# A change to a kernel

A Trainium2 kernel in raw Bass. Each change is traced through the code before it is run; then its result is given, and at the end why.

## The inputs

The reference program's inputs, by name, type and shape:

~~~text
x: float32 [6250, 256]
src: int32 [100000]
dst: int32 [100000]
L0_gnn_W_w: float32 [256, 256]
L0_gnn_W_b: float32 [256]
L0_gnn_a_w: float32 [512]
L0_gnn_a_b: float32 [1]
L0_mix_Wq: float32 [256, 256]
L0_mix_bq: float32 [256]
L0_mix_Wk: float32 [256, 256]
L0_mix_bk: float32 [256]
L0_mix_Wv: float32 [256, 256]
L0_mix_bv: float32 [256]
L0_mix_Wo: float32 [256, 256]
L0_mix_bo: float32 [256]
L0_mix_W1: float32 [256, 1024]
L0_mix_b1: float32 [1024]
L0_mix_W2: float32 [1024, 256]
L0_mix_b2: float32 [256]
L0_mix_ln1_g: float32 [256]
L0_mix_ln1_b: float32 [256]
L0_mix_ln2_g: float32 [256]
L0_mix_ln2_b: float32 [256]
L0_ffn_router_w1: float32 [256, 128]
L0_ffn_router_b1: float32 [128]
L0_ffn_router_w2: float32 [128, 6]
L0_ffn_router_b2: float32 [6]
L0_ffn_expert_w1: float32 [6, 256, 256]
L0_ffn_expert_b1: float32 [6, 256]
L0_ffn_expert_w2: float32 [6, 256, 256]
L0_ffn_expert_b2: float32 [6, 256]
L0_ffn_expert_w3: float32 [6, 256, 256]
L0_ffn_expert_b3: float32 [6, 256]
~~~

## The kernel

This version passes the check below. Parts that the changes do not touch are left out, as marked.

~~~python
import concourse.bass as bass
from concourse import mybir
from contextlib import ExitStack
F32 = mybir.dt.float32
I32 = mybir.dt.int32
U32 = mybir.dt.uint32
ALU = mybir.AluOpType
ACT = mybir.ActivationFunctionType
AX = mybir.AxisListType
N, D, E = 6250, 256, 100000
R = 125
RW = R + 1
# ... lines 13 to 23 left out
FF, RH, NX = 1024, 128, 6
# ... lines 25 to 35 left out
MR = 256
MT = (2 * N - NX) // MR + NX
REG = -(-N // MR) * MR
ROWS = NX * REG + MR
MW = D + NX + 2
RB6 = 6
# ... lines 42 to 44 left out
    it, per, j = step
# ... lines 46 to 54 left out
    for it in range(2):
# ... lines 56 to 60 left out
    for it in range(NC // 2 - 1, NC // 2 + 1):
# ... lines 62 to 64 left out
    def step(it, h, slot, now=True):
# ... lines 66 to 82 left out
def gps_kernel(nc, x, src, dst, gW, gWb, ga, gab, Wq, bq, Wk, bk, Wv, bv, Wo, bo, W1, b1, W2, b2,
# ... lines 84 to 86 left out
    moe_rows = nc.dram_tensor("moe_rows", [ROWS, MW], F32, kind="Internal").ap()
    slots = nc.dram_tensor("sorted_slots", [SLOTS, 2], I32, kind="Internal").ap()
    with ExitStack() as ctx:
        def sb(name, shape, dt=F32):
            return ctx.enter_context(nc.sbuf_tensor(name, shape, dt))
        def sem(name):
            return ctx.enter_context(nc.semaphore(name))
        bank = [ctx.enter_context(nc.psum_tensor(f"bank{i}", [128, 512], F32)) for i in range(8)]
# ... lines 95 to 115 left out
            def take(*shape):
                n = 1
                for s in shape:
                    n *= s
                a = area[:, place[0]:place[0] + n]
                place[0] += n
                assert place[0] <= AREA, place[0]
                if len(shape) == 2:
                    a = a.rearrange("p (a b) -> p a b", a=shape[0])
                if len(shape) == 3:
                    a = a.rearrange("p (a b c) -> p a b c", a=shape[0], b=shape[1])
                return a
            take.place = place
            return take
        take = carve(0)
# ... lines 131 to 171 left out
        def norm_in(dve, c, k, bias):
            mine = m_ln[k]
            dve.wait_ge(mine, at(c, 4, 1))
            nc.vector.tensor_tensor(y1[0:R, k, :, :], y1[0:R, k, :, :], bias[0:R, :].unsqueeze(1).to_broadcast([R, 2, D]), ALU.add).then_inc(mine, 1)
# ... lines 176 to 197 left out
        def root(act, c, k):
            act.wait_ge(m_va[k], at(c, 1, 1))
            wait(act, m_x1 if k == 0 else m_y, at(c))
            nc.scalar.activation(lv[0:R, k, :], mv[0:R, k, :, 1], ACT.Ln, bias=eps[0:R, :]).then_inc(m_lv[k], 1)
            act.wait_ge(m_lv[k], at(c, 1, 1))
            nc.scalar.activation(rs[0:R, k, :], lv[0:R, k, :], ACT.Exp, scale=-0.5).then_inc(m_rs[k], 1)
        def rows(t):
            return xn[:, bass.ds(t, 1), :].rearrange("p a b -> p (a b)")
# ... lines 206 to 300 left out
        with nc.Block() as block:
            @block.sync
            def _(sp):
                last = E - (L - 1) * COLS
                for arr, to in ((src, srci), (dst, dsti)):
                    for a, b in ((0, 112), (112, L - 1)):
                        sp.dma_start(to[a:b, :], arr[a * COLS:b * COLS].rearrange("(p c) -> p c", c=COLS)).then_inc(edges_in, 16)
                    sp.dma_start(to[L - 1:L, 0:last], arr[(L - 1) * COLS:E].rearrange("(p c) -> p c", p=1)).then_inc(edges_in, 16)
                for i in range(NC):
                    sp.dma_start(xn[:, 2 * i:2 * i + 2, :],
                                 x[CH * i:CH * (i + 1), :].rearrange("(t p) d -> p t d", p=R)).then_inc(x_in, 16)
                with sp.Fori(0, NC) as it:
                    for j in range(2):
                        t = (it, 2, j)
                        sp.wait_ge(p_row, at(t, 1, 1))
                        sp.dma_start(table[bass.ds(at(t, R), R), :], whs[0:R, j, :]).then_inc(p_out[j], 16)
                for j in range(2):
                    sp.wait_ge(p_out[j], 16 * NC)
                def store(c, j):
                    sp.wait_ge(m_x1, at(c, 1, 1))
                    sp.dma_start(x1_rows[bass.ds(at(c, R), R), :], x1[0:R, j, :, :].rearrange("p t d -> p (t d)")).then_inc(x1_out[j], 16)
                attention(lambda: None, lambda c, j, left: store(c, j), sp)
                for j in range(2):
                    sp.wait_ge(x1_out[j], 16 * (NC // 2 + 1 - j))
            @block.gpsimd
            def _(g):
                empty = area[:, 0:2 * SLOTS // 128].rearrange("p (s k) -> p s k", k=2)
                g.iota(empty[:, :, 0:1].bitcast(I32), pattern=[[1, SLOTS // 128], [0, 1]], base=0, channel_multiplier=SPREAD).then_inc(const_step, 1)
# ... lines 329 to 331 left out
                g.iota(iota_row[:, :], pattern=[[1, RW]], base=0, channel_multiplier=0, allow_small_or_imprecise_dtypes=True)
                g.iota(iota_blk[:, :], pattern=[[1, NT]], base=0, channel_multiplier=0, allow_small_or_imprecise_dtypes=True)
                g.iota(iota_g[:, :], pattern=[[1, NG]], base=0, channel_multiplier=0, allow_small_or_imprecise_dtypes=True)
                g.iota(iota8[:, :], pattern=[[1, 8]], base=0, channel_multiplier=0, allow_small_or_imprecise_dtypes=True)
# ... lines 336 to 338 left out
                g.affine_select(out=ident[:, :], in_=ident[:, :], compare_op=ALU.not_equal, fill=1.0, base=0,
                                pattern=[[-1, 128]], channel_multiplier=1)
                g.wait_ge(prefilled, 16)
                g.affine_select(out=tri, in_=ones[:, :], compare_op=ALU.is_gt, fill=0.0, base=0,
                                pattern=[[1, 128]], channel_multiplier=-1)
                heads = diag_mask.rearrange("p (h e) -> p h e", h=4)
                g.affine_select(out=heads, in_=ones[:, :].rearrange("p (h e) -> p h e", h=4), compare_op=ALU.is_ge,
                                fill=0.0, base=0, pattern=[[-HD, 4], [0, HD]], channel_multiplier=1).then_inc(const_step, 1)
                g.wait_ge(const_step, 5)
                g.affine_select(out=heads, in_=heads, compare_op=ALU.is_ge, fill=0.0, base=HD - 1,
# ... lines 349 to 359 left out
                def scatter(it, first):
                    for s in range(2):
# ... lines 362 to 365 left out
                        g.tensor_copy(stage_pos[:, s, :], posi[:, bass.ds(col, STAGE)])
                        g.tensor_copy(stage_pay[:, s, :, :], pay[:, bass.ds(col, STAGE), :]).then_inc(staged, 1)
                        g.wait_ge(staged, it * 2 + s + 1)
                        hold(g)
                        for c in range(STAGE):
                            g.indirect_dma_start(out=slots, out_offset=bass.IndirectOffsetOnAxis(ap=stage_pos[:, s, c:c + 1], axis=0),
# ... lines 372 to 379 left out
            def _(dve):
# ... lines 381 to 404 left out
                with dve.Fori(0, NT // FEW) as a:
# ... lines 406 to 410 left out
                    V.tensor_copy(tot[:, bass.ds(a * FEW, FEW)], few_tots).then_inc(count_step, 1)
# ... lines 412 to 428 left out
                def scan(b, j):
                    dve.wait_ge(mask_ready, at(b, 1, 1))
                    wait(dve, placed, at(b, 1, -1))
                    V.tensor_tensor_scan(cums[j % 2], onesl, masks[j % 5], off[:, bass.ds(at(b), 1)], ALU.mult, ALU.add).then_inc(scanned, 1)
# ... lines 433 to 450 left out
                with dve.Fori(0, NT) as t:
                    V.bn_stats(sts[:, bass.ds(t, 1), :].rearrange("p a b -> p (a b)"),
                               xn[:, bass.ds(t, 1), :].rearrange("p a b -> p (a b)")).then_inc(ln_step, 1)
# ... lines 454 to 465 left out
                def normalise(t, j):
                    wait(dve, p_tp, at(t, 1, -1))
                    V.tensor_scalar(xs[0:R, 0, j, :], rows(at(t)), mvs[:, bass.ds(at(t), 1), 0], rstd_all[:, bass.ds(at(t), 1)],
                                    ALU.subtract, ALU.mult).then_inc(xn_ready, 1)
                def proj(t, j):
# ... lines 471 to 485 left out
                    V.tensor_copy(fd[:, bass.ds(at(t), 1)], whs[0:R, j, D:D + 1])
                    V.tensor_copy(fr[:, bass.ds(at(t), 1)], fr_one[0:R, j:j + 1]).then_inc(p_wh, 1)
# ... lines 488 to 532 left out
                def prepare(c, j):
                    for r in range(2):
                        t = at(c, 2, r)
                        last_p = V.tensor_scalar(xs[0:R, j, r, :], rows(t), mvs[:, bass.ds(t, 1), 0], rstd_all[:, bass.ds(t, 1)],
# ... lines 537 to 554 left out
            def _(act):
                A = nc.scalar
# ... lines 557 to 561 left out
                for a, b in ((0, per // 2), (per // 2, per)):
                    act.dma_start(moe_rows.rearrange("(p r) c -> p r c", p=128)[:, a:b, :],
                                  blank.unsqueeze(1).to_broadcast([128, b - a, MW])).then_inc(blanked, 16)
                act.wait_ge(count_step, 3 * NT // FEW)
                def mask(it, h):
                    for j in range(2):
                        b = (it, SOME, h + j)
                        wait(act, mask_ready, at(b, 1, -1))
                        A.activation(dists[j % 2], blk, ACT.Abs, bias=iota_blk[:, bass.ds(at(b), 1)], scale=-1.0).then_inc(mask_dist, 1)
                    for j in range(2):
# ... lines 572 to 574 left out
                        A.activation(masks[(h + j) % 5], dists[j % 2], ACT.Relu, bias=ones[:, 0:1], scale=-1.0).then_inc(mask_ready, 1)
# ... lines 576 to 581 left out
                A.activation(rstd_all[:, :], mvs[:, :, 1], ACT.Sqrt, bias=eps[0:R, :]).then_inc(sd_ready, 1)
                A.preload_act_table_set("natural_log_exp_and_others")
                def proj(t, j):
                    act.wait_ge(p_tp, at(t, 1, 1))
                    wait(act, p_wk, at(t, 1, -1))
                    A.copy(xnT[:, j, :, 0:R], bank[j][:, 0:2 * R].rearrange("p (k n) -> p k n", k=2)).then_inc(p_tc, 1)
                def keys(t, j):
                    act.wait_ge(p_kb, at(t, 1, 1))
                    wait(act, p_kv, at(t, 1, -1))
                    A.activation(ke[0:R, j, :], kb[0:R, j, :], ACT.Exp)
                    A.activation(kr[0:R, j, :], kb[0:R, j, :], ACT.Relu).then_inc(p_ke, 1)
# ... lines 593 to 601 left out
                def attend_in(c, j):
                    act.wait_ge(m_xt, at(c, 1, 1))
                    wait(act, m_q, at(c, 1, -1))
                    A.copy(xnT[:, j, :, :], bank[XB][:, 0:2 * CH].rearrange("p (k n) -> p k n", k=2)).then_inc(m_xc, 1)
                def attend_q(c, j):
                    act.wait_ge(m_q, at(c, 1, 1))
                    wait(act, m_phi, at(c))
                    for m in range(2):
                        A.activation(qe[:, m, :], bank[QB][:, m * CH:(m + 1) * CH], ACT.Exp, bias=bias_q[:, m:m + 1])
                    for m in range(2):
                        last = A.activation(qr[:, m, :], bank[QB][:, m * CH:(m + 1) * CH], ACT.Relu, bias=bias_q[:, m:m + 1])
                    last.then_inc(m_qa, 1)
                def denominators(c):
                    act.wait_ge(m_nd, at(c, 1, 1))
                    wait(act, m_o, at(c))
                    A.activation(att, bank[DEN][:, 0:2 * CH].rearrange("p (m n) -> p m n", m=2), ACT.Identity,
                                 bias=small[:, :]).then_inc(m_den, 1)
# ... lines 619 to 719 left out
        take = carve(graph)
# ... lines 721 to 754 left out
        with nc.Block() as block:
            @block.sync
            def _(sp):
                def load(s, j):
                    if j % 2 == 0:
                        wait(sp, a_s, at(s, 1, 2 - RG))
                        sp.dma_start(payi[:, j % RG:j % RG + 2, :, :].rearrange("p g t k -> p g (t k)"),
                                     slots[bass.ds(at(s, GS), 2 * GS), :].rearrange("(g p t) k -> p g (t k)", g=2, t=GT)).then_inc(pay_in[j % RG // 2], 16)
                def load_x1(c, j):
                    wait(sp, m_ln[1], at(c, 4, -7))
                    sp.dma_start(x1[0:R, j, :, :].rearrange("p t d -> p (t d)"), x1_rows[bass.ds(at(c, R), R), :]).then_inc(x1_in[j], 16)
# ... lines 766 to 770 left out
                together(sp, [(0, load)], feed)
            @block.gpsimd
            def _(g):
                last_node = g.to_reg(N - 1)
                def gather(s, j):
# ... lines 776 to 779 left out
                    for t in range(GT):
                        g.indirect_dma_start(out=gath[:, j % RG, t, :], out_offset=None, in_=table,
                                             in_offset=bass.IndirectOffsetOnAxis(ap=payi[:, j % RG, t, 0:1], axis=0),
# ... lines 783 to 785 left out
            def _(dve):
# ... lines 787 to 790 left out
                blocks = [dve.alloc_register(f"block{i}") for i in range(4)]
                def block_of(j):
                    return dve.snap(blocks[j % 4], min_val=0, max_val=NT - 1)
# ... lines 794 to 807 left out
                def group_peak(s, j):
# ... lines 809 to 811 left out
                    dve.reg_load(blocks[j % 4], group_block[0:1, bass.ds(at(s), 1)])
# ... lines 813 to 815 left out
                    V.tensor_copy(frm[0:R, b, 0:1], fr[:, bass.ds(r, 1)])
                def row_score(s, j):
# ... lines 818 to 820 left out
                    V.tensor_tensor(gt[0:R, b:b + 1], gmax[0:R, b:b + 1], fr_c[:, bass.ds(r, 1)], ALU.add).then_inc(d_m, 1)
# ... lines 822 to 825 left out
                def new_max(s, j):
# ... lines 827 to 830 left out
                    V.tensor_tensor(frm[0:R, b, 1:2], gl[0:R, b:b + 1], mrun[0:R, bass.ds(r, 1)], ALU.max).then_inc(d_m, 1)
                def old_less_new(s, j):
# ... lines 833 to 836 left out
                    V.tensor_tensor(gd[0:R, b:b + 1], mrun[0:R, bass.ds(r, 1)], frm[0:R, b, 1:2], ALU.subtract).then_inc(d_m, 1)
                def keep_max(s, j):
# ... lines 839 to 842 left out
                    V.tensor_copy(mrun[0:R, bass.ds(r, 1)], frm[0:R, b, 1:2]).then_inc(d_frm, 1)
# ... lines 844 to 862 left out
                def gather_up(s, j):
# ... lines 864 to 868 left out
                    row = acc[:, bass.ds(r, 1), :].rearrange("p a b -> p (a b)")
# ... lines 870 to 876 left out
                def feed_norm(c, j):
                    norm_out(dve, c, 1, y1[0:R, 1, :, :], g2, be2).then_inc(m_y, 1)
                    dve.wait_ge(m_y, at(c, 1, 1))
                    both_rows = xn[:, bass.ds(at(c, 2), 2), :]
# ... lines 881 to 892 left out
            def _(act):
                A = nc.scalar
                A.preload_act_table_set("natural_log_exp_and_others")
                def spread(s, j):
# ... lines 897 to 899 left out
                    A.activation(hot[0:R, b, :], bank[XT[j % 2]][0:R, :], ACT.Sign).then_inc(a_hot, 1)
                def rescale(s, j):
# ... lines 902 to 904 left out
                    A.activation(alpha[0:R, j % 5:j % 5 + 1], gd[0:R, b:b + 1], ACT.Exp).then_inc(a_alpha, 1)
                def apart(s, j):
# ... lines 907 to 909 left out
                    for t in range(GT):
                        last = A.activation(dist[:, b, t, :], iota_row[:, :], ACT.Abs, bias=payr[:, j % RG, t, 1:2], scale=-1.0)
                    last.then_inc(a_dist, 1)
                def weigh(s, j):
# ... lines 914 to 917 left out
                    for t in range(GT):
                        last = A.activation(sm[:, b, t, :], dist[:, b, t, :], ACT.Exp, bias=e4[:, b, t:t + 1], scale=-10000.0)
                    last.then_inc(a_s, 1)
                def feed_in(c, j):
                    act.wait_ge(m_t1, at(c, 1, 1))
                    wait(act, m_h, at(c, 4))
                    A.copy(x1T, bank[TB][:, 0:2 * CH].rearrange("p (k n) -> p k n", k=2)).then_inc(m_tc1, 1)
                def hidden(c, p):
                    act.wait_ge(m_h, at(c, 4, p + 1))
                    wait(act, m_ff, at(c))
                    for i in range(2):
                        f = 2 * p + i
                        last = A.activation(hT[:, f, :], bank[HB[p % 2]][:, i * CH:(i + 1) * CH], ACT.Relu, bias=bias_1[:, f:f + 1])
# ... lines 931 to 1005 left out
        take = carve(0)
        w_x1, w_x2, w_x3 = (take(2 * NX, D) for _ in range(3))
        b_x1, b_x2 = take(2 * NX), take(2 * NX)
        b_x3 = take(NX, D)
        ej_i, base_i = take(MT).bitcast(I32), take(MT).bitcast(I32)
        kept = take.place[0]
        w_r1 = take(2, RH)
        w_r2 = take(NX)
        b_r1 = take(1)
        b_r2 = take(NX)
        tri3 = take(128)
        inv6 = take(NX)
        reg6 = take(NX)
        iota_j = take(MT)
# ... lines 1020 to 1027 left out
        lg, lm, pe_, prob, p2, eq, iw, oh1, oh2, sel, ca, cb, pp, q1, q2 = (take(ST, NX) for _ in range(15))
# ... lines 1029 to 1031 left out
        cum = take(NS + 1, NX)
        csum = take(NX)
        nt6, ti6, tf6, te6, tg6, dl6 = (take(NX) for _ in range(6))
        cmp_j, cmd_j = take(MT, NX), take(MT, NX)
        ej_f, base_f = take(MT), take(MT)
# ... lines 1037 to 1074 left out
        loadsx = [
            (w_x1, ew1.rearrange("e (k p) n -> p (e k) n", p=128)), (w_x2, ew2.rearrange("e (k p) n -> p (e k) n", p=128)),
            (w_x3, ew3.rearrange("e (k p) n -> p (e k) n", p=128)), (b_x1, eb1.rearrange("e (m p) -> p (e m)", p=128)),
            (b_x2, eb2.rearrange("e (m p) -> p (e m)", p=128)), (b_x3, eb3.partition_broadcast(128)),
        ]
        with nc.Block() as block:
            @block.sync
            def _(sp):
                for to, frm_ in loads3:
                    sp.dma_start(to, frm_, allow_slow_non_contiguous=True).then_inc(w3_in, 16)
                for to, frm_ in loadsx:
                    sp.dma_start(to, frm_, allow_slow_non_contiguous=True).then_inc(wx_in, 16)
                for g in range(NS):
                    sp.wait_ge(d_x2, NP * (g + 1))
                    sp.dma_start(out[g * ST * R:(g + 1) * ST * R, :].rearrange("(t p) d -> p t d", p=R),
                                 xn[:, g * ST:(g + 1) * ST, :]).then_inc(base_out, 16)
                sp.wait_ge(base_out, 16 * NS)
                sp.wait_ge(wx_in, 16 * len(loadsx))
            @block.gpsimd
            def _(g_):
                g_.affine_select(out=tri3, in_=ones[:, :], compare_op=ALU.is_gt, fill=0.0, base=0,
                                 pattern=[[1, 128]], channel_multiplier=-1)
                g_.iota(inv6, pattern=[[-1, NX]], base=NX, channel_multiplier=0, allow_small_or_imprecise_dtypes=True)
                g_.iota(reg6, pattern=[[REG, NX]], base=0, channel_multiplier=0, allow_small_or_imprecise_dtypes=True)
                g_.iota(iota_j, pattern=[[1, MT]], base=0, channel_multiplier=0, allow_small_or_imprecise_dtypes=True)
                g_.iota(ids, pattern=[[R, NT]], base=0, channel_multiplier=1).then_inc(c3, 1)
                last_row = g_.to_reg(ROWS - 1)
                g_.wait_ge(c3, 1)
                for g in range(NS):
# ... lines 1104 to 1111 left out
                    for i in range(ST):
                        for k in range(2):
                            g_.indirect_dma_start(out=moe_rows, out_offset=bass.IndirectOffsetOnAxis(ap=posi3[0:R, b, k, i:i + 1], axis=0),
# ... lines 1115 to 1119 left out
            def _(dve):
# ... lines 1121 to 1152 left out
                def along(a):
                    return a[0:R, :].unsqueeze(2).to_broadcast([R, ST, NX])
                def across(a):
                    return a[0:R, :].unsqueeze(1).to_broadcast([R, ST, NX])
                def route(g):
# ... lines 1158 to 1161 left out
                    step(V.tensor_tensor(lg[0:R], bank[LG[b]][0:R, 0:ST * NX].rearrange("p (t e) -> p t e", e=NX), across(b_r2), ALU.add))
# ... lines 1163 to 1192 left out
                    V.tensor_tensor(pay3[0:R, b, :, D:D + NX], ca[0:R], cb[0:R], ALU.add).then_inc(d_cw, 1)
                    dve.wait_ge(t_rank, g + 1)
                    step(V.tensor_tensor(pp[0:R], bank[PB][0:R, 0:ST * NX].rearrange("p (t e) -> p t e", e=NX), across(reg6), ALU.add))
# ... lines 1196 to 1209 left out
                step(V.tensor_scalar(ti6.bitcast(I32), bank[PB][:, 0:NX], MR / 2 - 0.5, 1.0 / MR, ALU.add, ALU.mult))
                step(V.tensor_copy(nt6, ti6.bitcast(I32)))
                step(V.tensor_scalar(tf6, nt6, float(MR), None, ALU.mult))
                step(V.tensor_tensor(tg6, bank[PB][:, 0:NX], tf6, ALU.is_gt))
                step(V.tensor_tensor(nt6, nt6, tg6, ALU.add))
                step(V.scalar_tensor_tensor(tf6, nt6, -1.0, iota8[:, 0:NX], ALU.add, ALU.bypass))
                step(V.scalar_tensor_tensor(tg6, tf6, float(MR), bank[PB][:, 0:NX], ALU.mult, ALU.is_ge))
                step(V.tensor_tensor(nt6, nt6, tg6, ALU.subtract))
                step(V.tensor_tensor_scan(te6, ones[:, 0:NX], nt6, 0.0, ALU.mult, ALU.add))
                step(V.tensor_scalar(dl6, nt6, -float(MR), float(REG), ALU.mult, ALU.add))
                step(V.tensor_tensor(cmp_j, iota_j.unsqueeze(2).to_broadcast([128, MT, NX]), te6.unsqueeze(1).to_broadcast([128, MT, NX]), ALU.is_ge))
                V.tensor_reduce(ej_f, cmp_j, AX.X, ALU.add)
                step(V.tensor_tensor(cmd_j, cmp_j, dl6.unsqueeze(1).to_broadcast([128, MT, NX]), ALU.mult))
                step(V.tensor_reduce(base_f, cmd_j, AX.X, ALU.add))
                step(V.scalar_tensor_tensor(base_f, iota_j, float(MR), base_f, ALU.mult, ALU.add))
                V.tensor_scalar(ej_i, ej_f, float(NX - 1), None, ALU.min)
                step(V.tensor_scalar(base_i, base_f, float(NX * REG), None, ALU.min))
            @block.scalar
            def _(act):
                A = nc.scalar
                A.preload_act_table_set("natural_log_exp_and_others")
                def relus(g):
                    act.wait_ge(z3, 3)
                    for i in range(ST):
                        t = g * ST + i
                        A.activation(acc[:, t, 0:D], acc[:, t, 0:D], ACT.Relu, scale=rec[0:R, t:t + 1]).then_inc(a_relu, 1)
                def root(g):
                    act.wait_ge(d_va, g + 1)
                    A.activation(lv3[0:R, :], mv3[0:R, g % 2, :, 1], ACT.Ln, bias=eps[0:R, :]).then_inc(a_lv, 1)
                    act.wait_ge(a_lv, g + 1)
                    A.activation(rs3[0:R, :], lv3[0:R, :], ACT.Exp, scale=-0.5).then_inc(a_rs, 1)
                def features(g):
# ... lines 1242 to 1244 left out
                    for i in range(ST):
                        A.activation(pay3[0:R, g % 2, i, 0:D], xn[:, g * ST + i, :], ACT.Identity, bias=nm3[0:R, i:i + 1],
                                     scale=rs3[0:R, i:i + 1]).then_inc(a_feat, 1)
                def turned(c):
# ... lines 1249 to 1251 left out
                    A.copy(featT[:, c % 2, :, :], bank[FT[c % 2]][:, 0:2 * CH].rearrange("p (k n) -> p k n", k=2)).then_inc(a_ft, 1)
                def hidden(c):
                    act.wait_ge(w3_in, 16 * len(loads3))
                    act.wait_ge(t_r, c + 1)
                    if c >= 2:
                        act.wait_ge(t_lg, c - 1)
                    A.activation(rh[:, c % 2, :], bank[RB[c % 2]][:, 0:CH], ACT.Relu, bias=b_r1).then_inc(a_rh, 1)
                relus(0)
                for g in range(NS):
                    root(g)
                    features(g)
                    for c in range(g * NP, (g + 1) * NP):
                        turned(c)
                        if c > g * NP:
                            hidden(c - 1)
                    hidden((g + 1) * NP - 1)
                    if g + 1 < NS:
                        relus(g + 1)
                    act.wait_ge(d_lm, g + 1)
                    A.activation(pe_[0:R], lm[0:R], ACT.Exp).then_inc(a_pe, 1)
                    act.wait_ge(d_dd, g + 1)
                    A.activation(ee[0:R, :], dd[0:R, :], ACT.Exp).then_inc(a_ee, 1)
            @block.tensor
            def _(pe):
                T = nc.tensor
                def turn(c):
                    pe.wait_ge(a_feat, 2 * c + 2)
                    if c >= 2:
                        pe.wait_ge(a_ft, c - 1)
                    g, i = c // NP, 2 * (c % NP)
                    for k in range(2):
                        for r in range(2):
                            last = T.transpose(bank[FT[c % 2]][:, k * CH + r * R:k * CH + (r + 1) * R],
                                               pay3[0:R, g % 2, i + r, k * 128:(k + 1) * 128], ident[0:R, 0:R])
                    last.then_inc(t_ft, 1)
                def router(c):
                    pe.wait_ge(w3_in, 16 * len(loads3))
                    pe.wait_ge(a_ft, c + 1)
                    if c >= 2:
                        pe.wait_ge(a_rh, c - 1)
                    for k in range(2):
                        last = T.matmul(bank[RB[c % 2]][:, 0:CH], w_r1[:, k, :], featT[:, c % 2, k, :], start=(k == 0), stop=(k == 1))
                    last.then_inc(t_r, 1)
                def logits(c):
                    pe.wait_ge(a_rh, c + 1)
                    g, i = c // NP, 2 * (c % NP)
                    if g >= 2:
                        pe.wait_ge(d_lm, g - 1)
                    for r in range(2):
                        last = T.matmul(bank[LG[g % 2]][0:R, (i + r) * NX:(i + r + 1) * NX], rh[:, c % 2, r * R:(r + 1) * R], w_r2,
                                        start=True, stop=True)
                    last.then_inc(t_lg, 1)
                def ranks(g):
                    pe.wait_ge(c3, 1)
                    pe.wait_ge(d_sel, g + 1)
                    if g > 0:
                        pe.wait_ge(d_cum, g)
                        pe.wait_ge(d_pos, g)
                    T.matmul(bank[PB][0:R, 0:ST * NX], tri3[0:R, 0:R], sel[0:R].rearrange("p t e -> p (t e)"), start=True, stop=False)
                    for i in range(ST - 1):
                        T.matmul(bank[PB][0:R, (i + 1) * NX:ST * NX], ones[0:R, 0:R],
                                 sel[0:R, i, :].unsqueeze(1).to_broadcast([R, ST - 1 - i, NX]), start=False, stop=False, skip_group_check=True)
                    T.matmul(bank[PB][0:R, 0:ST * NX], ones[0:R, 0:R], cum[0:R, g, :].unsqueeze(1).to_broadcast([R, ST, NX]),
                             start=False, stop=True).then_inc(t_rank, 1)
                for g in range(NS):
                    for c in range(g * NP, (g + 1) * NP):
                        turn(c)
                        if c > g * NP:
                            router(c - 1)
                        if c > g * NP + 1:
                            logits(c - 2)
                    last = (g + 1) * NP - 1
                    router(last)
                    logits(last - 1)
                    logits(last)
                    ranks(g)
                pe.wait_ge(d_cum, NS)
                pe.wait_ge(d_pos, NS)
                T.matmul(bank[PB][:, 0:NX], ones[0:R, :], cum[0:R, NS, :], start=True, stop=True).then_inc(t_cnt, 1)
        take = carve(kept)
# ... lines 1332 to 1347 stand in the diff
        a_u = sem("a_u")
        t_m = sem("t_m")
        a_m = sem("a_m")
        t_d = sem("t_d")
        d_wb = sem("d_wb")
        d_y = sem("d_y")
        added = sem("added")
# ... lines 1355 to 1368 stand in the diff
                for j in range(MT):
                    g.wait_ge(d_y, 2 * j + 2)
                    if j > 0:
                        g.wait_ge(added, 32 * j)
                    for s in range(2):
                        g.indirect_dma_start(out=out, out_offset=bass.IndirectOffsetOnAxis(ap=rowi[:, j % RB6, s, MW - 2:MW - 1], axis=0),
                                             in_=yo[:, j % 3, s, :], in_offset=None, bounds_check=last_node, oob_is_err=False,
                                             compute_op=ALU.add).then_inc(added, 16)
                g.wait_ge(added, 32 * MT)
            @block.vector
            def _(dve):
                V = nc.vector
# ... lines 1381 to 1407 stand in the diff
                        V.tensor_scalar(wb3[:, s, :], b_x3[:, bass.ds(e, 1), :].rearrange("p a b -> p (a b)"),
                                        rowt[:, j % RB6, s, bass.ds(e + D, 1)], None, ALU.mult).then_inc(d_wb, 1)
                def weighed(j):
                    e = expert(j)
                    dve.wait_ge(t_d, j + 1)
                    if j >= 3:
                        dve.wait_ge(added, 32 * (j - 2))
                    for s in range(2):
# ... lines 1416 to 1433 stand in the diff
                def turned(j):
                    act.wait_ge(t_t, j + 1)
                    if j >= 2:
# ... lines 1437 to 1456 stand in the diff
                turned(1)
                for j in range(MT):
                    if j + 1 < MT:
                        up(j + 1)
                    mid(j)
                    if j + 2 < MT:
                        turned(j + 2)
            @block.tensor
# ... lines 1465 to 1471 stand in the diff
                        for s in range(2):
                            last = T.transpose(bank[TB2][:, k * MR + s * 128:k * MR + (s + 1) * 128],
# ... lines 1474 to 1480 stand in the diff
                    for m in range(2):
                        for k in range(2):
                            last = T.matmul(bank[H1[j % 2]][:, m * MR:(m + 1) * MR], s_x1[:, j % 2, k, m * 128:(m + 1) * 128], rowT[:, j % 2, k, :],
# ... lines 1484 to 1490 stand in the diff
                    for m in range(2):
                        for k in range(2):
                            last = T.matmul(bank[H2[j % 2]][:, m * MR:(m + 1) * MR], s_x2[:, j % 2, k, m * 128:(m + 1) * 128], h1[:, j % 2, k, :],
# ... lines 1494 to 1500 stand in the diff
                    for s in range(2):
                        for k in range(2):
                            last = T.matmul(bank[YB[j % 2]][:, s * D:(s + 1) * D], h2[:, j % 2, k, s * 128:(s + 1) * 128], s_x3[:, j % 2, k, :],
                                            start=(k == 0), stop=(k == 1))
                    last.then_inc(t_d, 1)
                turn(0)
                up(0)
                turn(1)
                for j in range(MT):
                    if j + 1 < MT:
                        up(j + 1)
                    mid(j)
                    if j + 2 < MT:
                        turn(j + 2)
                    if j > 0:
                        down(j - 1)
                down(MT - 1)
_INS = ['x', 'src', 'dst', 'L0_gnn_W_w', 'L0_gnn_W_b', 'L0_gnn_a_w', 'L0_gnn_a_b', 'L0_mix_Wq', 'L0_mix_bq', 'L0_mix_Wk',
        'L0_mix_bk', 'L0_mix_Wv', 'L0_mix_bv', 'L0_mix_Wo', 'L0_mix_bo', 'L0_mix_W1', 'L0_mix_b1', 'L0_mix_W2', 'L0_mix_b2',
        'L0_mix_ln1_g', 'L0_mix_ln1_b', 'L0_mix_ln2_g', 'L0_mix_ln2_b', 'L0_ffn_router_w1', 'L0_ffn_router_b1',
        'L0_ffn_router_w2', 'L0_ffn_router_b2', 'L0_ffn_expert_w1', 'L0_ffn_expert_b1', 'L0_ffn_expert_w2',
        'L0_ffn_expert_b2', 'L0_ffn_expert_w3', 'L0_ffn_expert_b3']
_OUTS = [((N, D), 'float32')]
def kernel(**inputs):
    import numpy as _np
    import concourse.bacc as _bacc
    from concourse import mybir as _mybir
    from concourse.bass_utils import run_bass_kernel_spmd as _run
    nc = _bacc.Bacc("TRN2", target_bir_lowering=False, num_devices=1)
    arrays, args = {}, []
    for name in _INS:
        a = _np.ascontiguousarray(inputs[name])
        arrays[f"in_{name}_dram"] = a
        args.append(nc.dram_tensor(f"in_{name}_dram", a.shape, _mybir.dt.from_np(a.dtype), kind="ExternalInput").ap())
    for i, (shape, dtype) in enumerate(_OUTS):
        dt = _mybir.dt.from_np(_np.dtype(dtype))
        args.append(nc.dram_tensor(f"out_{i}_dram", shape, dt, kind="ExternalOutput").ap())
    gps_kernel(nc, *args)
    r = _run(nc, [arrays], core_ids=[0])
    return r.results[0]["out_0_dram"]
~~~

## The check

Each version is built for the chip and then run in the instruction-level simulator with its race detector on. The run must end, and the outputs must be finite and agree with the reference within bounds. A version can fail by a data race, a semaphore race, a deadlock, NaN or inf, wrong values, a read of memory that it has not written, or a refusal by the build. The simulator fills memory that was never written with NaN and refuses most reads of bytes that still belong to an earlier tile.

## Change 1, to the kernel above

~~~diff
--- before.py
+++ after.py
@@ -1332,16 +1332,17 @@
         rowt = take(RB6, 2, MW)
         rowi = rowt.rearrange("p a b c -> p (a b c)").bitcast(I32).rearrange("p (a b c) -> p a b c", a=RB6, b=2)
         s_x1, s_x2, s_x3 = (take(2, 2, D) for _ in range(3))
-        s_b1, s_b2 = take(2, 2), take(2, 2)
+        s_b = take(4, 4)
         rowT = take(2, 2, MR)
         h1, h2 = take(2, 2, MR), take(2, 2, MR)
         wb3 = take(2, D)
         yo = take(3, 2, D)
         TB2, H1, H2, YB = 0, (1, 2), (3, 4), (5, 6)
-        row_in = [sem(f"row_in{i}") for i in range(RB6)]
-        s_w1 = sem("s_w1")
-        s_w2 = sem("s_w2")
-        s_w3 = sem("s_w3")
+        row_in = [sem(f"row_in{i}") for i in range(3)]
+        s_w1 = [sem(f"s_w1_{i}") for i in range(2)]
+        s_bw = sem("s_bw")
+        s_w2 = [sem(f"s_w2_{i}") for i in range(2)]
+        s_w3 = [sem(f"s_w3_{i}") for i in range(2)]
         t_t = sem("t_t")
         a_t = sem("a_t")
         t_u = sem("t_u")
@@ -1355,14 +1356,44 @@
         with nc.Block() as block:
             @block.sync
             def _(sp):
-                regs = [sp.alloc_register(f"base{i}") for i in range(2)]
+                bases = [sp.alloc_register(f"base{i}") for i in range(2)]
+                experts = [sp.alloc_register(f"of{i}") for i in range(4)]
+                def expert(j):
+                    return sp.snap(experts[j % 4], min_val=0, max_val=NX - 1)
+                def rows_of(j):
+                    sp.reg_load(bases[j % 2], base_i[0:1, j:j + 1])
+                    b = sp.snap(bases[j % 2], min_val=0, max_val=NX * REG)
+                    if j >= RB6:
+                        sp.wait_ge(added, 32 * (j - RB6 + 1))
+                    sp.dma_start(rowt[:, j % RB6, :, :], moe_rows[bass.ds(b, MR), :].rearrange("(p s) c -> p s c", s=2)).then_inc(row_in[j % 3], 16)
+                def weights1(j):
+                    sp.reg_load(experts[j % 4], ej_i[0:1, j:j + 1])
+                    if j >= 2:
+                        sp.wait_ge(t_u, j - 1)
+                    sp.dma_start(s_x1[:, j % 2, :, :], w_x1[:, bass.ds(expert(j) * 2, 2), :]).then_inc(s_w1[j % 2], 16)
+                def weights2(j):
+                    if j >= 2:
+                        sp.wait_ge(t_m, j - 1)
+                    sp.dma_start(s_x2[:, j % 2, :, :], w_x2[:, bass.ds(expert(j) * 2, 2), :]).then_inc(s_w2[j % 2], 16)
+                def weights3(j):
+                    if j >= 2:
+                        sp.wait_ge(t_d, j - 1)
+                    sp.dma_start(s_x3[:, j % 2, :, :], w_x3[:, bass.ds(expert(j) * 2, 2), :]).then_inc(s_w3[j % 2], 16)
+                rows_of(0)
+                weights1(0)
+                rows_of(1)
+                weights1(1)
+                weights2(0)
+                for j in range(2, 4):
+                    rows_of(j)
                 for j in range(MT):
-                    sp.reg_load(regs[j % 2], base_i[0:1, j:j + 1])
-                    b = sp.snap(regs[j % 2], min_val=0, max_val=NX * REG)
-                    if j >= RB6:
-                        sp.wait_ge(t_t, j - RB6 + 1)
-                        sp.wait_ge(added, 32 * (j - RB6 + 1))
-                    sp.dma_start(rowt[:, j % RB6, :, :], moe_rows[bass.ds(b, MR), :].rearrange("(p s) c -> p s c", s=2)).then_inc(row_in[j % RB6], 16)
+                    weights3(j)
+                    if j + 1 < MT:
+                        weights2(j + 1)
+                    if j + 2 < MT:
+                        weights1(j + 2)
+                    if j + 4 < MT:
+                        rows_of(j + 4)
             @block.gpsimd
             def _(g):
                 last_node = g.to_reg(N - 1)
@@ -1381,27 +1412,16 @@
                 regs = [dve.alloc_register(f"expert{i}") for i in range(4)]
                 def expert(j):
                     return dve.snap(regs[j % 4], min_val=0, max_val=NX - 1)
-                def stage1(j):
+                def biases(j):
                     dve.reg_load(regs[j % 4], ej_i[0:1, j:j + 1])
                     e = expert(j)
-                    if j >= 2:
-                        dve.wait_ge(t_u, j - 1)
-                        dve.wait_ge(a_u, j - 1)
-                    V.tensor_copy(s_b1[:, j % 2, :], b_x1[:, bass.ds(e * 2, 2)])
-                    V.tensor_copy(s_x1[:, j % 2, :, :], w_x1[:, bass.ds(e * 2, 2), :]).then_inc(s_w1, 1)
-                def stage2(j):
+                    if j >= 4:
+                        dve.wait_ge(a_m, j - 3)
+                    V.tensor_copy(s_b[:, j % 4, 0:2], b_x1[:, bass.ds(e * 2, 2)])
+                    V.tensor_copy(s_b[:, j % 4, 2:4], b_x2[:, bass.ds(e * 2, 2)]).then_inc(s_bw, 1)
+                def weighed_bias(j):
                     e = expert(j)
-                    if j >= 2:
-                        dve.wait_ge(t_m, j - 1)
-                        dve.wait_ge(a_m, j - 1)
-                    V.tensor_copy(s_b2[:, j % 2, :], b_x2[:, bass.ds(e * 2, 2)])
-                    V.tensor_copy(s_x2[:, j % 2, :, :], w_x2[:, bass.ds(e * 2, 2), :]).then_inc(s_w2, 1)
-                def stage3(j):
-                    e = expert(j)
-                    if j >= 2:
-                        dve.wait_ge(t_d, j - 1)
-                    V.tensor_copy(s_x3[:, j % 2, :, :], w_x3[:, bass.ds(e * 2, 2), :]).then_inc(s_w3, 1)
-                    dve.wait_ge(row_in[j % RB6], 16 * (j // RB6 + 1))
+                    dve.wait_ge(t_t, j + 1)
                     if j > 0:
                         dve.wait_ge(d_y, 2 * j)
                     for s in range(2):
@@ -1416,18 +1436,15 @@
                         dve.wait_ge(d_wb, 2 * j + s + 1)
                         V.scalar_tensor_tensor(yo[:, j % 3, s, :], bank[YB[j % 2]][:, s * D:(s + 1) * D],
                                                rowt[:, j % RB6, s, bass.ds(e + D, 1)], wb3[:, s, :], ALU.mult, ALU.add).then_inc(d_y, 1)
-                stage1(0)
-                stage1(1)
-                stage2(0)
+                biases(0)
+                biases(1)
                 for j in range(MT + 1):
                     if j + 2 < MT:
-                        stage1(j + 2)
-                    if j + 1 < MT:
-                        stage2(j + 1)
+                        biases(j + 2)
                     if j > 0:
                         weighed(j - 1)
                     if j < MT:
-                        stage3(j)
+                        weighed_bias(j)
             @block.scalar
             def _(act):
                 A = nc.scalar
@@ -1437,20 +1454,20 @@
                         act.wait_ge(t_u, j - 1)
                     A.copy(rowT[:, j % 2, :, :], bank[TB2][:, :].rearrange("p (k n) -> p k n", k=2)).then_inc(a_t, 1)
                 def up(j):
-                    act.wait_ge(s_w1, j + 1)
+                    act.wait_ge(s_bw, j + 1)
                     act.wait_ge(t_u, j + 1)
                     if j >= 2:
                         act.wait_ge(t_m, j - 1)
                     for m in range(2):
-                        last = A.activation(h1[:, j % 2, m, :], bank[H1[j % 2]][:, m * MR:(m + 1) * MR], ACT.Relu, bias=s_b1[:, j % 2, m:m + 1])
+                        last = A.activation(h1[:, j % 2, m, :], bank[H1[j % 2]][:, m * MR:(m + 1) * MR], ACT.Relu, bias=s_b[:, j % 4, m:m + 1])
                     last.then_inc(a_u, 1)
                 def mid(j):
-                    act.wait_ge(s_w2, j + 1)
+                    act.wait_ge(s_bw, j + 1)
                     act.wait_ge(t_m, j + 1)
                     if j >= 2:
                         act.wait_ge(t_d, j - 1)
                     for m in range(2):
-                        last = A.activation(h2[:, j % 2, m, :], bank[H2[j % 2]][:, m * MR:(m + 1) * MR], ACT.Relu, bias=s_b2[:, j % 2, m:m + 1])
+                        last = A.activation(h2[:, j % 2, m, :], bank[H2[j % 2]][:, m * MR:(m + 1) * MR], ACT.Relu, bias=s_b[:, j % 4, 2 + m:3 + m])
                     last.then_inc(a_m, 1)
                 turned(0)
                 up(0)
@@ -1465,7 +1482,7 @@
             def _(pe):
                 T = nc.tensor
                 def turn(j):
-                    pe.wait_ge(row_in[j % RB6], 16 * (j // RB6 + 1))
+                    pe.wait_ge(row_in[j % 3], 16 * (j // 3 + 1))
                     if j > 0:
                         pe.wait_ge(a_t, j)
                     for k in range(2):
@@ -1474,7 +1491,7 @@
                                                rowt[:, j % RB6, s, k * 128:(k + 1) * 128], ident[:, :])
                     last.then_inc(t_t, 1)
                 def up(j):
-                    pe.wait_ge(s_w1, j + 1)
+                    pe.wait_ge(s_w1[j % 2], 16 * (j // 2 + 1))
                     pe.wait_ge(a_t, j + 1)
                     if j >= 2:
                         pe.wait_ge(a_u, j - 1)
@@ -1484,7 +1501,7 @@
                                             start=(k == 0), stop=(k == 1))
                     last.then_inc(t_u, 1)
                 def mid(j):
-                    pe.wait_ge(s_w2, j + 1)
+                    pe.wait_ge(s_w2[j % 2], 16 * (j // 2 + 1))
                     pe.wait_ge(a_u, j + 1)
                     if j >= 2:
                         pe.wait_ge(a_m, j - 1)
@@ -1494,7 +1511,7 @@
                                             start=(k == 0), stop=(k == 1))
                     last.then_inc(t_m, 1)
                 def down(j):
-                    pe.wait_ge(s_w3, j + 1)
+                    pe.wait_ge(s_w3[j % 2], 16 * (j // 2 + 1))
                     pe.wait_ge(a_m, j + 1)
                     if j >= 2:
                         pe.wait_ge(d_y, 2 * (j - 1))
~~~

### Trace

1. The diff, hunk by hunk.
   - Hunk 1: `s_b1, s_b2` become `s_b = take(4, 4)`. `row_in` shrinks from `RB6` = 6 semaphores to 3. `s_w1`, `s_w2`, `s_w3` become pairs, and `s_bw` is new.
   - Hunk 2: SP gains `experts` registers and `rows_of`, `weights1`, `weights2`, `weights3`, which DMA into `rowt` (6 slots) and `s_x1/2/3` (2 slots). The `t_t` wait before a `rowt` refill is gone.
   - Hunk 3: DVE loses the weight copies and keeps `biases` into `s_b[:, j % 4]`. `weighed_bias` waits on `t_t` instead of `row_in`.
   - Hunk 4: the DVE call order is rebuilt on these functions.
   - Hunk 5: ACT `up` and `mid` wait on `s_bw` and read `s_b`.
   - Hunks 6 to 9: PE waits on `row_in[j % 3]` and on `s_w1/2/3[j % 2]`, in multiples of 16.

2. Constants. MT = (12500 - 6)//256 + 6 = 48 + 6 = 54. The area grows from 4 + 4 to 16 words per partition, which is 32 bytes, so no sum is needed. Semaphores in these lines go from 6 + 3 = 9 to 3 + 7 = 10.

3. Operands. Each weight DMA copies a [128, 2, 256] F32 slice of `w_x*` to `s_x*`, SBUF to SBUF, from SP, with no cast and equal shapes. `w_x*` is complete by `sp.wait_ge(wx_in, 16 * len(loadsx))` in the earlier block. `ej_i` and `base_i` are DVE results of the earlier block, and `kept` is taken after both, so the new carve does not cover them. `s_b[:, j % 4, 0:2]` has the shape of `b_x1[:, bass.ds(e * 2, 2)]`. These close.

4. Weight slots. Can `weights1(j)` overwrite `s_x1[j % 2]` while `up(j-2)` reads it? It waits `t_u >= j - 1`, which is `up(j-2)` finished. For j = 2 that is `t_u >= 1`; for j = 53 it is 52. `weights2` waits `t_m >= j - 1` and `weights3` waits `t_d >= j - 1`, for `mid(j-2)` and `down(j-2)`. The slots are safe.

5. Weight semaphores. Can two DMAs be in flight on `s_w1[0]`? `weights1(2)` is issued after `up(0)` completed, and `up(0)` had passed `pe.wait_ge(s_w1[j % 2], 16 * (j // 2 + 1))` at 16. So the first DMA was consumed before the second could count. The same holds for `s_w2` through `mid` and for `s_w3` through `down`. In the middle, `weights1(20)` needs `t_u >= 19`, so `up(18)` had seen s_w1[0] = 160. These semaphores close.

6. Expert registers on SP. `experts[j % 4]` is loaded in `weights1(j)` and last used in `weights3(j)`. In loop trip j, `weights3(j)` comes before `weights1(j + 2)`, so indices j to j+2 are live at most, and four registers hold them. `bases` is consumed at once. On DVE, `biases(j + 2)` is followed by `weighed(j - 1)`: four live indices in four registers.

7. Bias slots. `biases(j)` for j >= 4 waits `a_m >= j - 3`, so ACT has finished `mid(j-4)`, and `up(j-4)` stands before it on ACT. For j = 4 the wait is 1. ACT reads after `s_bw >= j + 1`, which the second copy of `biases(j)` raises. Is the first copy covered by that increment? The Trainium skill gives the VectorE queue as strict FIFO with a pipeline flush after each op, and the reader sits behind a semaphore from the later instruction. That closes.

8. Row slots. Does losing `sp.wait_ge(t_t, j - RB6 + 1)` expose `rowt`? The remaining wait is `added >= 32 * (j - 5)`. For j = 6 it is 32: both scatters of tile 0. They follow `d_y >= 2`, which follows `t_d >= 1`, hence `mid(0)`, `up(0)`, `a_t >= 1` and `turn(0)`. The `wb3` reads of `rowt` precede `d_wb`, which `weighed` awaits. Every reader is done, so the wait was redundant. `weighed_bias` reads `rowt` after `t_t >= j + 1`, and `turn(j)` had itself waited for the row DMA, so visibility there is only as good as PE's row wait.

9. Deadlock. In SP trip j, `weights3(j)` needs `down(j-2)`. PE runs that in its trip j-1, after `up(j)`, `mid(j-1)` and `turn(j+1)`. Their inputs come from SP trips j-2, j-2 and j-3. `weights2(j+1)` needs `mid(j-1)`, and `weights1(j+2)` needs `up(j)`; both have their weights already. `rows_of(j+4)` needs `added >= 32 * (j - 1)`, tile j-2, which needs `weights3(j-2)` and `weighed(j-2)` in DVE trip j-1. Before it DVE runs `biases(j+1)`, waiting `a_m >= j - 2`, available. No cycle appears. At the end, the guards stop at 53 on all engines.

10. Row semaphores, first trips. SP issues:
   - `rows_of(0)` with `row_in[0]` +16
   - `weights1(0)`
   - `rows_of(1)` with `row_in[1]`
   - `weights1(1)`, `weights2(0)`
   - `rows_of(2)` with `row_in[2]`
   - `rows_of(3)` with `row_in[3 % 3]` = `row_in[0]` +16

   Is there a wait between `rows_of(0)` and `rows_of(3)` that shows DMA 0 complete? `weights1` and `weights2` wait only for j >= 2, and `rows_of` only for j >= 6. No wait stands between them. DMAs 0 and 3 can both be in flight on `row_in[0]`, and PE's `turn(0)` waits `row_in[0] >= 16`.

11. Could queue order rescue this? The Trainium skill's DMA page says completion is not FIFO per issuing engine. It adds that with two DMAs in flight on one semaphore, a wait for the first can pass on the early engine completions of the second, and asks for one semaphore per in-flight slot. So `row_in[0] >= 16` may be met partly by DMA 3 while partitions of `rowt` slot 0 are unwritten. The suspicion stands.

12. Middle trip. `rows_of(j + 4)` shares its semaphore with `rows_of(j + 1)`. The strongest waits before it are `t_u >= j + 1`, `t_m >= j`, `t_d >= j - 1` and `added >= 32 * (j - 1)`. On PE, `turn(j+1)` comes after both `up(j)` and `mid(j-1)`, so none of these waits implies it. For j = 10, `rows_of(14)` adds to `row_in[2]` knowing `up(10)` finished, while `turn(11)` may not yet have passed `row_in[2] >= 64`. The overlap recurs to the last such call, `rows_of(53)` at j = 49, against `turn(50)`. Six per-slot semaphores had been protected by the `added` wait; three are not, with four rows prefetched.

13. Weighing. Weight slots, bias slots, registers and progress all close. The fault is `row_in` at three semaphores with a lead of four. It is met at `turn(0)`, the first PE wait of this block, because nothing in SP's program orders the increments of DMA 3 behind that wait. The stale read of `rowt` would be its consequence, possible only on some schedules, while the ambiguity of the wait is structural. The forecast is a semaphore race on `row_in[0]`. What doubt remains is whether the detector treats same-queue DMA increments as ordered.

Verdict before the run: it fails with a semaphore race (chance of passing: 10 in 100).

### Result

The version failed with a semaphore race.

~~~text
SemaphoreRace: SP (I-11582) increments semaphore 234:row_in0 from 16 to 32 and is not ordered after PE (I-18681)'s wait for it >= 16, which can be met by SP (I-11521) (incremented it to 16) and also by this update: on hardware the wait may pass after either.
~~~

## Trying a fix

Step 10 found this: SP's `rows_of(0)` and `rows_of(3)` raise `row_in0` to 16 and 32, and PE's wait for 16 is `turn(0)`'s. Step 12 holds too. `rows_of` must wait for `turn(j - 3)` from its fourth call on; this keeps three semaphores.

~~~diff
--- before.py
+++ after.py
@@ -1366,4 +1366,6 @@
                     if j >= RB6:
                         sp.wait_ge(added, 32 * (j - RB6 + 1))
+                    if j >= 3:
+                        sp.wait_ge(t_t, j - 2)
                     sp.dma_start(rowt[:, j % RB6, :, :], moe_rows[bass.ds(b, MR), :].rearrange("(p s) c -> p s c", s=2)).then_inc(row_in[j % 3], 16)
                 def weights1(j):
~~~

`t_t >= j - 2` means `turn(j - 3)` has passed its wait on the shared semaphore, so each later increment follows it. The new risk is a deadlock. `rows_of(3)` needs only row 0; in trip j, `rows_of(j + 4)` needs `turn(j + 1)`, whose row comes from trip j-3 and whose preceding `up(j)` and `mid(j-1)` take weights from trip j-2. No cycle and no new semaphore results. A hidden second race is the main doubt. Chance of passing: 88 in 100.

The patched version passed the check.

The run confirms that waiting for `turn(j - 3)` ends the race without deadlock; the patched version was not run on a chip. It cures the fault and keeps three semaphores. "Step 12 holds too" is false: from row 6 on, `weights3` already orders the increment through `t_d`, so "from its fourth call on" is needed only for rows 3 to 5. The patch gives up issuing those three before `turn(0)` to `turn(2)`.

## Why change 1 failed

The rule: an increment that a wait for at least a count did not count, but that could help meet it too, must be ordered after that wait, or after the increments that the wait counted. For the wait in `turn(0)`, the increment of `rows_of(3)` is ordered after neither. Before the change, `row_in[j % RB6]` gave each slot its own semaphore, and the `t_t` and `added` waits stood before a slot's refill.

A chip could be harmed (not run): by the rule in step 11, `turn(0)` could read partitions of `rowt` that have not landed.

The trace in hindsight. The verdict's forecast was right. Step 10 decided it, and step 11 gave the chip's rule.

Step 12 is false: "none of these waits implies it". `weights3(j)` waits `t_d >= j - 1` from j = 2, so `down(j-2)` is done, and PE issues it after `turn(j+1)`, as step 9 itself says. At j = 10, `down(8)` follows `turn(11)`, so row 14 is ordered. "The overlap recurs to the last such call" is false too: only rows 3, 4 and 5 are exposed, against turns 0, 1 and 2. The step's last sentence, that three semaphores are not protected by the `added` wait, is false from row 6 on: `rows_of(j)` then waits for the scatters of tile j-6, which follow `down(j-6)`, and PE issues that after `turn(j-3)`.

The result settles step 13's doubt: the checker does not treat increments issued from one SP queue as ordered for this wait.

To carry over. When several DMA transfers share a semaphore and a wait counts only the earlier of them, check for each reuse that the issuer has waited on something after the consumer's wait for the earlier transfer, or on something after that wait's counted increments, above all in the prologue, where guards such as `if j >= 2` drop the waits that order the steady loop.
